# A change to a kernel

A Trainium2 kernel in raw Bass. Each change is traced through the code before it is run; then its result is given, and at the end why.

## The inputs

From the reference program:

~~~python
kernel_name = 'mk_seq_preln_d1_jaxref_r2_c3e78d'
~~~

The reference program's inputs, by name, type and shape:

~~~text
L0_attn_x: float32 [2, 8192, 512]
L0_attn_Wq: float32 [512, 512]
L0_attn_bq: float32 [512]
L0_attn_Wk: float32 [512, 512]
L0_attn_bk: float32 [512]
L0_attn_Wv: float32 [512, 512]
L0_attn_bv: float32 [512]
L0_attn_Wg1: float32 [512, 16]
L0_attn_bg1: float32 [16]
L0_attn_Wg2: float32 [16, 512]
L0_attn_bg2: float32 [512]
L0_ffn_router_w: float32 [64, 512]
L0_ffn_w_gate: float32 [64, 512, 384]
L0_ffn_w_up: float32 [64, 512, 384]
L0_ffn_w_down: float32 [64, 384, 512]
L0_ffn_ws_gate_up: float32 [512, 768]
L0_ffn_ws_down: float32 [384, 512]
~~~

## The kernel

This version passes the check below. Parts that the changes do not touch are left out, as marked.

~~~python
import math
from contextlib import ExitStack
import concourse.bass as bass
from concourse import mybir
ACT = mybir.ActivationFunctionType
ALU = mybir.AluOpType
AX = mybir.AxisListType
f32, f32r, bf16, i32 = mybir.dt.float32, mybir.dt.float32r, mybir.dt.bfloat16, mybir.dt.int32
P = 128
DIM = 512
KC = DIM // P
H, D = 16, 32
C = 64
# ... lines 14 to 17 left out
NTOK = BATCH * LEN
TB = 256
NT = TB // P
NCH = TB // C
NBLK = NTOK // TB
E, TOPK, CAP = 64, 8, 256
F = 384
FC = F // P
SLOTS = E * CAP
ST = CAP // P
# ... lines 28 to 30 left out
NEG = -3.0e38
NOWHERE = 32768
# ... lines 33 to 38 stand in the diff
           "X2Ta": 3, "X2Tb": 0, "RL": 1, "GU0": 2, "RLT": 3, "GU1": 0, "GU2": 1, "KTok0": 2, "KTok1": 0, "DK": 3,
           "DN0": 1, "DN1": 2}
JOBS = list(BANK_OF)
PROJECT = ["G1", "Qa", "G2a", "Qb", "G2b", "Ka", "Kb", "V0", "V1", "KTok0", "KTok1", "DK"]
class Event:
    def __init__(self, sem, n, early):
        self.sem, self.n, self.early = sem, n, early
    def after(self, block, k):
        return self.early + self.n * block + k + 1
class Turn:
    def __init__(self, pair, odd):
        self.pair, self.odd = pair, odd
    def value(self, event, k=None, back=0):
        k = event.n - 1 if k is None else k
        return self.pair * (2 * event.n) + event.after(self.odd - back, k)
    def next(self, n=1):
        return Turn(self.pair, self.odd + n)
    @property
    def buf(self):
        return self.odd % 2
def layer_kernel(nc, x, Wq, bq, Wk, bk, Wv, bv, Wg1, bg1, Wg2, bg2, router_w, w_gate, w_up, w_down,
                 ws_gate_up, ws_down, out):
    x_rows = x.rearrange("b l d -> (b l) d").rearrange("(n t p) d -> n p t d", t=NT, p=P)
    out_flat = out.rearrange("b l d -> (b l) d")
# ... lines 63 to 77 stand in the diff
            return ctx.enter_context(nc.sbuf_tensor(name, shape, dt))
        def sem(name):
            return ctx.enter_context(nc.semaphore(name))
        ident = sb("ident", [P, P])
# ... lines 82 to 90 stand in the diff
        wsgu = [sb(f"wsgu{i}", [P, KC, 2 * F], f32r) for i in "hl"]
        wsd = [sb(f"wsd{i}", [P, FC, DIM], f32r) for i in "hl"]
# ... lines 93 to 98 left out
        bvb = sb("bvb", [P, DIM])
        b1 = sb("b1", [GP, 1])
# ... lines 101 to 107 stand in the diff
        ve1 = sb("ve1", [P, NT])
        rs1 = sb("rs1", [P, NT])
        sh1 = sb("sh1", [P, NT])
        XN = sb("XN", [P, NT, DIM])
        XT = [sb(f"XT{i}", [P, KC, TB], f32r) for i in "hl"]
        z1 = sb("z1", [GP, TB])
        t1 = sb("t1", [GP, TB])
        s1 = sb("s1", [GP, TB])
        AL = sb("AL", [P, KC, TB])
        EX = sb("EX", [P, KC, TB])
# ... lines 118 to 124 left out
        S = sb("S", [P, KC, D])
        U = sb("U", [P, KC, D])
        R = sb("R", [P, NCH, KC, D])
        MX = [sb(f"MX{i}", [P, 8]) for i in range(2)]
        PR = [sb(f"PR{i}", [P, 8, C]) for i in range(2)]
# ... lines 130 to 143 left out
        PB = sb("PB", [P, NT, E])
        rsu = sb("rsu", [P, NT])
        rre = sb("rre", [P, NT])
        top = sb("top", [P, NT, 8])
# ... lines 148 to 162 stand in the diff
        bank = [ctx.enter_context(nc.psum_tensor(f"bank{i}", [P, 512], f32)) for i in range(GB)]
        sa = ctx.enter_context(nc.psum_tensor("sa", [P, 2, 512], f32))
        pt_bank = ctx.enter_context(nc.psum_tensor("pt_bank", [P, 512], f32))
        ot_bank = ctx.enter_context(nc.psum_tensor("ot_bank", [P, 512], f32))
        begun = sem("begun")
        consts_made = sem("consts_made")
# ... lines 169 to 175 stand in the diff
        w_low = sem("w_low")
        pool_chain = sem("pool_chain")
        pe_apart, dve_apart, pool_apart = (sem(f"{e}_apart") for e in ("pe", "dve", "pool"))
        primed = []
        def event(name, n=1):
            primed.append(Event(sem(name), n, n))
            return primed[-1]
# ... lines 183 to 190 stand in the diff
        xn_ready = event("xn_ready")
# ... lines 192 to 241 left out
        m_ready = event("m_ready")
# ... lines 243 to 249 stand in the diff
        hh_ready = event("hh_ready", 3)
# ... lines 251 to 254 left out
        READ = {"DK": (dk_used, 0), "G1": (g1_tanh, 1),
# ... lines 256 to 259 left out
                "RLT": (logits_shifted, 0), "GU0": (gu_ready, 0),
# ... lines 261 to 267 stand in the diff
            return [w[:, 0:chunks, i:i + TB] for i in range(0, width, TB)]
        stages = [QT[0], QT[1], KT[0], KT[1], QD, KD, V, X2, KTok, AL, EX]
        staged = []
        for w, src, chunks, width in ((wq, Wq, KC, DIM), (wk, Wk, KC, DIM), (wv, Wv, KC, DIM),
                                      (wsgu, ws_gate_up, KC, 2 * F), (wsd, ws_down, FC, DIM)):
# ... lines 273 to 284 left out
        def _(sp):
            def load_x(t):
                sp.dma_start(X[t.buf][:, :, :], x_rows[t.pair * 2 + t.odd, :, :, :]).then_inc(x_loaded.sem, 16)
            sp.wait_ge(begun, 1)
            load_x(Turn(0, 0))
            for (dst, _, _, src), come in zip(staged[:-1], piece_in):
                sp.dma_start(dst, src).then_inc(come, 16)
            sp.wait_ge(gate_clear, 1)
            sp.dma_start(wg1_f[:, :, 0:GH], Wg1.rearrange("(c p) n -> p c n", p=P)).then_inc(weights_in, 16)
            sp.dma_start(wg2[0:GH, :], Wg2).then_inc(weights_in, 16)
            sp.dma_start(rw, router_w).then_inc(weights_in, 16)
            for dst, src in ((bq4, bq), (bk4, bk), (b2, bg2)):
                sp.dma_start(dst[:, :], src.rearrange("(c p) -> p c", p=P)).then_inc(weights_in, 16)
# ... lines 298 to 305 stand in the diff
                    sp.dma_start(X[t.buf][:, :, :], x_rows[0, :, :, :]).then_inc(x_loaded.sem, 16)
                else:
                    load_x(Turn(t.pair, t.odd + 2))
                sp.wait_ge(rows_ready.sem, t.value(rows_ready))
# ... lines 310 to 315 stand in the diff
            end = NBLK // 2 - 1
            for odd in range(2):
                turn(Turn(end, odd), True)
# ... lines 319 to 324 stand in the diff
            def link(ins):
                links[0] += 1
                ins.then_inc(pool_chain, 1)
                pool.wait_ge(pool_chain, links[0])
            for ev in primed:
                pool.sem_inc(ev.sem, ev.early)
            pool.sem_inc(begun, 1)
# ... lines 332 to 338 stand in the diff
            link(nc.gpsimd.memset(causal[:, :], 0.0))
            for h in range(2):
                link(nc.gpsimd.affine_select(out=causal[h * C:(h + 1) * C, :], in_=causal[h * C:(h + 1) * C, :],
                                             compare_op=ALU.is_ge, fill=NEG, base=0, pattern=[[-1, C]],
                                             channel_multiplier=1))
            link(nc.gpsimd.memset(decay_mask[:, :], math.sqrt(D)))
            for h in range(2):
# ... lines 346 to 359 stand in the diff
            link(nc.gpsimd.memset(keep[:, 0:NBLK:NBLK // BATCH], 0.0))
            nc.gpsimd.memset(neg_half[:, :], -0.5).then_inc(consts_made, 1)
            pool.wait_ge(consts_made, 1)
# ... lines 363 to 371 left out
            def decayed_q(t):
# ... lines 373 to 376 left out
                nc.gpsimd.tensor_tensor(QD[:, :, :], QT[t.buf][:, :, :], EX[:, :, :], ALU.mult).then_inc(qd_half.sem, 1)
# ... lines 378 to 381 left out
                nc.gpsimd.tensor_tensor(first, first, bc(r, HC), ALU.mult).then_inc(qd_ready.sem, 1)
            def decayed_k(t):
# ... lines 384 to 387 left out
                apart(pool, pool_apart)
                nc.gpsimd.tensor_tensor(KD[:, :, :], KT[t.buf][:, :, :], AL[:, :, :], ALU.mult).then_inc(kd_half.sem, 1)
                pool.wait_ge(kd_half.sem, t.value(kd_half))
                apart(pool, pool_apart)
# ... lines 392 to 413 stand in the diff
                    for k in range(NT):
                        rstd2(t, k)
# ... lines 416 to 422 stand in the diff
                act.wait_ge(shift1_ready.sem, t.value(shift1_ready))
                act.wait_ge(xt_filled.sem, t.value(xt_filled, back=1))
                for k in range(NT):
                    ins = nc.scalar.activation(XN[:, k, :], X[t.buf][:, k, :], ACT.Identity, bias=sh1[:, k:k + 1],
                                               scale=rs1[:, k:k + 1])
                ins.then_inc(xn_ready.sem, 1)
# ... lines 429 to 434 left out
            def gate1(t):
                act.wait_ge(g1_filled.sem, t.value(g1_filled))
                act.wait_ge(s1_ready.sem, t.value(s1_ready, back=1))
                nc.scalar.activation(t1[:, :], bank_of("G1")[0:GP, 0:TB], ACT.Tanh, bias=b1h[:, :], scale=0.5).then_inc(g1_tanh.sem, 1)
                nc.scalar.activation(z1[:, :], bank_of("G1")[0:GP, 0:TB], ACT.Identity, bias=b1[:, :], scale=1.0).then_inc(g1_tanh.sem, 1)
# ... lines 440 to 459 left out
            def exp(t, u):
                b = u % 2
                act.wait_ge(max_ready.sem, t.value(max_ready, u))
                for j in range(8):
                    ins = nc.scalar.activation(PR[b][:, j, :], PR[b][:, j, :], ACT.Exp, bias=MX[b][:, j:j + 1], scale=1.0,
# ... lines 465 to 565 left out
        def _(pe):
            seen = []
            def take(job, t, jobs):
                at = jobs.index(job)
# ... lines 570 to 655 left out
            def scores(t, u):
                tile, half = divmod(u, 2)
                q, k, qd, kd = QT[t.buf], KT[t.buf], QD, KD
                def inter(rs):
                    for gl in range(2):
                        for cc in range(2):
                            at = (2 * tile + cc) * C
# ... lines 663 to 671 left out
                def intra():
                    for gl in range(2):
                        for cc in range(2):
                            at = (2 * tile + cc) * C
# ... lines 676 to 756 left out
            def turn_logits(t):
                b = take("RLT", t, JOBS)
                pe.wait_ge(lt_ready.sem, t.value(lt_ready))
                apart(pe, pe_apart)
                for tile in range(NT):
# ... lines 762 to 776 stand in the diff
                    for c in range(KC):
                        last = split_product(b[:, a * TB:(a + 1) * TB],
                                             both(wsgu, ALL, c, slice(a * F + m * P, a * F + (m + 1) * P)),
# ... lines 780 to 789 left out
            pe.wait_ge(consts_made, 1)
# ... lines 791 to 817 left out
            with pe.Fori(0, NBLK // 2) as pair:
                for odd in range(2):
# ... lines 820 to 866 left out
                    down(t, 1, (1, 2))
# ... lines 868 to 874 stand in the diff
                links[0] += 1
                t = links[1]
                dve.wait_ge(dve_chain, links[0] if t is None else t.pair * (2 * LINKS) + (START + t.odd * LINKS + links[0]))
            v = nc.vector
            def bc(ap, n):
                return ap.unsqueeze(2).to_broadcast([ap.shape[0], ap.shape[1], n])
            def mid(ap, n):
                return ap.unsqueeze(1).to_broadcast([ap.shape[0], n, ap.shape[1]])
            def segs(ap):
                return ap.rearrange("p c (s t) -> p (c s) t", t=HC)
            def norm1(t):
                dve.wait_ge(x_loaded.sem, t.value(x_loaded))
                for k in range(NT):
                    ins = v.bn_stats(st1[:, k, :], X[t.buf][:, k, :])
                link(ins)
                apart(dve, dve_apart)
                for k in range(NT):
                    ins = v.bn_aggr(mv1[:, k, :], st1[:, k, :])
                link(ins)
                v.tensor_scalar(ve1[:, :], mv1[:, :, 1], EPS, None, ALU.add).then_inc(var1_ready.sem, 1)
# ... lines 895 to 902 left out
            def decays(t):
# ... lines 904 to 907 left out
                for m in range(KC):
                    ins = v.tensor_tensor_scan(EX[:, m, :], EX[:, m, :], seg_start[:, :], 0.0, ALU.mult, ALU.add)
# ... lines 910 to 915 left out
            def inverse(t, m):
                ins = v.reciprocal(AL[:, m, :], AL[:, m, :])
# ... lines 918 to 927 left out
            def state(t, chunks):
                dve.wait_ge(dk_filled.sem, t.value(dk_filled))
                dve.wait_ge(ot_filled.sem, t.value(ot_filled, back=1))
                for c in chunks:
                    mid_f, end_f = FS[t.buf][:, :, c, 0], FS[t.buf][:, :, c, 1]
                    if c == 0:
                        ins = v.scalar_tensor_tensor(R[:, c, :, :], S[:, :, :], keep[:, bass.ds(t.pair * 2 + t.odd, 1)],
                                                     bc(mid_f, D), ALU.mult, ALU.mult)
                    else:
                        ins = v.tensor_tensor(R[:, c, :, :], S[:, :, :], bc(mid_f, D), ALU.mult)
# ... lines 938 to 940 left out
                    ins = v.tensor_tensor(U[:, :, :], R[:, c, :, :], dk, ALU.add)
# ... lines 942 to 998 left out
            def route_b(t):
# ... lines 1000 to 1004 left out
                for k in range(NT):
                    ins = v.max(top[:, k, :], PB[:, k, :])
                link(ins)
                apart(dve, dve_apart)
                for k in range(NT):
                    ins = v.match_replace(RP[:, k, :], top[:, k, :], PB[:, k, :], -1.0)
                link(ins)
                dve.wait_ge(pos_filled.sem, t.value(pos_filled, back=1))
                v.tensor_tensor(M[:, :, :], RP[:, :, :], PB[:, :, :], ALU.is_lt).then_inc(m_ready.sem, 1)
                dve.wait_ge(m_ready.sem, t.value(m_ready))
                link(v.tensor_tensor(PW[:, :, :], PB[:, :, :], M[:, :, :], ALU.mult))
                link(v.tensor_reduce(rsu[:, :], PW[:, :, :], AX.X, ALU.add))
                link(v.reciprocal(rre[:, :], rsu[:, :]))
# ... lines 1018 to 1041 stand in the diff
                v.tensor_tensor(XT[1][:, half, :], source.rearrange("p (a b) -> p a b", a=2),
                                XT[0][:, half, :].bitcast(f32), ALU.subtract).then_inc(ready.sem, 1)
# ... lines 1044 to 1049 left out
            def hidden(t, m):
# ... lines 1051 to 1054 left out
                v.scalar_tensor_tensor(WG[:, :], WG[:, :], 0.5, b[:, TB:2 * TB], ALU.mult, ALU.mult).then_inc(gu_ready.sem, 1)
            def hidden_low(t, m):
# ... lines 1057 to 1060 left out
                v.tensor_tensor(HT[1][:, m, :], WG[:, :], HT[0][:, m, :].bitcast(f32), ALU.subtract).then_inc(hl_ready.sem, 1)
            def total(t, k):
# ... lines 1063 to 1069 stand in the diff
            for i, (piece, high, low, _) in enumerate(staged):
                if i < len(piece_in):
                    dve.wait_ge(piece_in[i], 16)
                dve.wait_ge(w_high, i + 1)
                v.tensor_tensor(low, piece, high.bitcast(f32), ALU.subtract).then_inc(w_low, 1)
            dve.wait_ge(weights_in, 16 * WEIGHT_DMAS)
            dve.wait_ge(rw_ready, 1)
            v.tensor_tensor(rwT[1][:, :, :], bank[0][:, 0:KC * E].rearrange("p (a b) -> p a b", a=KC),
                            rwT[0][:, :, :].bitcast(f32), ALU.subtract).then_inc(w_low, 1)
# ... lines 1079 to 1094 left out
            with dve.Fori(0, NBLK // 2) as pair:
                for odd in range(2):
# ... lines 1097 to 1137 left out
                    xt_low(t.next(2))
                    route_b(t)
                    total(t, 0)
# ... lines 1141 to 1147 stand in the diff
            return ctx.enter_context(nc.sbuf_tensor(name, shape, dt))
# ... lines 1149 to 1155 stand in the diff
        XG = [sb(f"XG{i}", [P, ST, ROW + 1]) for i in range(2)]
        XH = [sb(f"XH{i}", [P, KC, CAP], f32r) for i in range(2)]
        XL = [sb(f"XL{i}", [P, KC, CAP], f32r) for i in range(2)]
        row_at = [sb(f"row_at{i}", [P, ST], i32) for i in range(2)]
        sum_at = sb("sum_at", [P, ST], i32)
# ... lines 1161 to 1166 left out
        HL = sb("HL", [P, FC, CAP], f32r)
# ... lines 1168 to 1170 left out
        def event(name, n=1):
# ... lines 1172 to 1182 stand in the diff
        gathered = [sem(f"rows_gathered{i}") for i in range(2)]
        sums_in = Event(sem("sums_gathered"), 16 * ST, 0)
        sums_out = Event(sem("sums_scattered"), 16 * ST, 0)
# ... lines 1186 to 1197 left out
        block = ctx.enter_context(nc.Block())
# ... lines 1199 to 1205 stand in the diff
                        sp.wait_ge(wl_ready.sem, split.value(wl_ready, (1, 3, 6)[i]))
                    sp.dma_start(WS[t.buf][:, i * WPART:(i + 1) * WPART].rearrange("p (c n) -> p c n", c=chunks),
                                 src.rearrange("e (c p) n -> e p c n", p=P)[e, :, :, :]).then_inc(w_in[t.buf], 16)
            for odd in range(2):
                load(Turn(0, odd), odd)
# ... lines 1211 to 1216 left out
            sp.wait_ge(w_in[0], 48 * (E // 2 + 1))
            sp.wait_ge(w_in[1], 48 * (E // 2))
        @block.gpsimd
        def _(pool):
            for ev in primed:
                pool.sem_inc(ev.sem, ev.early)
            pool.sem_inc(begun, 1)
            nc.gpsimd.memset(ident[:, :], 0.0).then_inc(ident_made, 1)
# ... lines 1225 to 1234 stand in the diff
                    nc.gpsimd.indirect_dma_start(
                        out=XG[t.buf][:, k, 0:ROW], out_offset=None, in_=norm_dram,
# ... lines 1237 to 1243 stand in the diff
                    nc.gpsimd.indirect_dma_start(
                        out=OG[:, k, :], out_offset=None, in_=out_flat,
                        in_offset=bass.IndirectOffsetOnAxis(ap=sum_at[:, k:k + 1], axis=0), bounds_check=NTOK - 1,
                        oob_is_err=False).then_inc(sums_in.sem, 16)
            def store_sums(t):
                for k in range(ST):
                    pool.wait_ge(sum_ready.sem, t.value(sum_ready, k))
                    apart(pool, pool_apart)
                    nc.gpsimd.indirect_dma_start(
                        out=out_flat, out_offset=bass.IndirectOffsetOnAxis(ap=sum_at[:, k:k + 1], axis=0),
                        in_=OG[:, k, :], in_offset=None, bounds_check=NTOK - 1,
# ... lines 1255 to 1263 stand in the diff
                    pool.wait_ge(xe_filled.sem, t.value(xe_filled))
# ... lines 1265 to 1275 stand in the diff
                for k in range(ST):
                    act.wait_ge(xe_filled.sem, t.value(xe_filled, k))
                    nc.scalar.activation(XH[t.buf][:, :, k * P:(k + 1) * P], bank[TURN[k]][:, :].rearrange("p (c s) -> p c s", c=KC),
                                         ACT.Copy).then_inc(xh_ready.sem, 1)
            def split_high(t, i):
                if i == 0:
                    act.wait_ge(w_in[t.buf], t.pair * 48 + 48 * (t.odd // 2 + 1))
                cols = PIECES[i]
                nc.scalar.activation(WH[t.buf][:, cols], WS[t.buf][:, cols], ACT.Copy).then_inc(wh_ready.sem, 1)
# ... lines 1285 to 1307 left out
        def _(pe):
# ... lines 1309 to 1317 left out
            with pe.Fori(0, E // 2) as pair:
                for odd in range(2):
# ... lines 1320 to 1322 left out
                    for m in range(FC):
                        pe.wait_ge(hf_ready.sem, t.value(hf_ready, m, back=1))
                        for a in range(2):
                            for c in range(KC):
                                at = a * WPART + c * F + m * P
# ... lines 1328 to 1334 left out
                    for m, k in ((0, 0), (1, 0), (0, 1), (1, 1), (2, 0), (2, 1)):
# ... lines 1336 to 1339 left out
                        at = 2 * WPART + m * DIM
                        high, low = HH[:, m, k * P:(k + 1) * P], HL[:, m, k * P:(k + 1) * P]
                        for i, (h, w) in enumerate(((high, WH), (high, WL), (low, WH))):
                            last = nc.tensor.matmul(bank[DOWN[k]][:, :], h, w[odd][:, at:at + DIM],
# ... lines 1344 to 1346 left out
        @block.vector
# ... lines 1348 to 1354 stand in the diff
            def take_weights(t):
                dve.wait_ge(gathered[t.buf], t.pair * (16 * ST) + 16 * ST * (t.odd // 2 + 1))
                v.tensor_copy(WC[t.buf][:, :], XG[t.buf][:, :, bass.ds(t.pair * 2 + (DIM + t.odd), 1)]
                              .rearrange("p k o -> p (k o)")).then_inc(wc_ready.sem, 1)
                dve.wait_ge(wc_ready.sem, t.value(wc_ready))
            def split_low(t, i):
                dve.wait_ge(wh_ready.sem, t.value(wh_ready, i))
                cols = PIECES[i]
                v.tensor_tensor(WL[t.buf][:, cols], WS[t.buf][:, cols], WH[t.buf][:, cols].bitcast(f32),
                                ALU.subtract).then_inc(wl_ready.sem, 1)
            def xl(t):
                for k in range(ST):
                    dve.wait_ge(xh_ready.sem, t.value(xh_ready, k))
                    part = slice(k * P, (k + 1) * P)
                    v.tensor_tensor(XL[t.buf][:, :, part], bank[TURN[k]][:, :].rearrange("p (c s) -> p c s", c=KC),
                                    XH[t.buf][:, :, part].bitcast(f32), ALU.subtract).then_inc(xl_ready.sem, 1)
            def hidden_low(t, m):
                dve.wait_ge(hh_ready.sem, t.value(hh_ready, m))
# ... lines 1373 to 1382 stand in the diff
                    for m in range(FC):
                        dve.wait_ge(gu_tanh.sem, t.value(gu_tanh, m))
                        b = bank[HID[m]]
                        v.scalar_tensor_tensor(WG[:, :], TG[:, :], 1.0, b[:, 0:CAP], ALU.add, ALU.mult).then_inc(wg_ready, 1)
                        dve.wait_ge(wg_ready, pair * 6 + (3 * odd + m + 1))
                        dve.wait_ge(hl_ready.sem, t.value(hl_ready, m, back=1))
                        v.scalar_tensor_tensor(HF[:, m, :], WG[:, :], 0.5, b[:, CAP:2 * CAP], ALU.mult,
                                               ALU.mult).then_inc(hf_ready.sem, 1)
                        dve.wait_ge(hf_ready.sem, t.value(hf_ready, m))
                        if m < 2:
                            split_low(t.next(), 2 * m)
                        hidden_low(t, m)
                        if m < 2:
                            split_low(t.next(), 2 * m + 1)
                    xl(t.next())
# ... lines 1398 to 1403 stand in the diff
                        v.scalar_tensor_tensor(OG[:, k, :], bank[DOWN[k]][:, :], WC[odd][:, k:k + 1], OG[:, k, :], ALU.mult,
                                               ALU.add).then_inc(sum_ready.sem, 1)
# ... lines 1406 to 1423 left out
~~~

## The check

Each version is built for the chip and then run in the instruction-level simulator with its race detector on. The run must end, and the outputs must be finite and agree with the reference within bounds. A version can fail by a data race, a semaphore race, a deadlock, NaN or inf, wrong values, a read of memory that it has not written, or a refusal by the build. The simulator fills memory that was never written with NaN and refuses most reads of bytes that still belong to an earlier tile. The race detector takes semaphore waits and drains, with what follows from them, as order. Queue order serves between TensorE's matmuls and transposes, except in the row-tile case below; on another engine it does not order a compute instruction's write after an earlier compute instruction's read, whatever the distance. It also counts as data races, when nothing orders them, two engines on one PSUM bank and 32-partition quadrant, reads included; two matmuls from different row tiles of one tiling mode into one bank and quadrant; and two Pool instructions in which different Q7 cores both read or both write the same 16 partitions, the cores being counted from each operand's start partition. A wait on an engine's compute instruction covers its earlier compute instructions. Most reads of SBUF or PSUM bytes last written under another tensor's name are refused, padding included.

## Change 1, to the kernel above

~~~diff
--- before.py
+++ after.py
@@ -33,6 +33,8 @@
 GB = 4
 WPART = KC * F
 WCOLS = 3 * WPART
+AHEAD = 3
+EARLY = (slice(0, AHEAD + 1), slice(AHEAD + 1, E))
 PIECES = ([slice(i * WPART // 2, (i + 1) * WPART // 2) for i in range(4)]
           + [slice(2 * WPART + i * DIM, 2 * WPART + (i + 1) * DIM) for i in range(FC)])
 BANK_OF = {"G1": 0, "Qa": 1, "G2a": 2, "Qb": 3, "G2b": 0, "Ka": 1, "Kb": 2, "ATr0": 3, "V0": 0, "V1": 1, "ATr1": 2,
@@ -63,15 +65,16 @@
     out_rows = out_flat.rearrange("(n t p) d -> n p t d", t=NT, p=P)
     norm_dram = nc.dram_tensor("norm_rows", (NTOK, ROW), f32, kind="Internal").ap()
     norm_rows = norm_dram.rearrange("(n t p) d -> n p t d", t=NT, p=P)
-    table_dram = nc.dram_tensor("slot_tokens", (SLOTS, 1), i32, kind="Internal").ap()
+    counts_dram = nc.dram_tensor("token_counts", (E * NBLK, TB), bf16, kind="Internal").ap()
+    ends_dram = nc.dram_tensor("block_ends", (E, NBLK), f32, kind="Internal").ap()
     with nc.allow_non_contiguous_dma(reason="small weights and per-row pieces"):
         phase_tokens(nc, x_rows, Wq, bq, Wk, bk, Wv, bv, Wg1, bg1, Wg2, bg2, router_w,
-                     ws_gate_up, ws_down, out_rows, norm_rows, table_dram)
-        phase_experts(nc, w_gate, w_up, w_down, out_flat, norm_dram, table_dram)
+                     ws_gate_up, ws_down, out_rows, norm_rows, counts_dram, ends_dram)
+        phase_experts(nc, w_gate, w_up, w_down, out_flat, norm_dram, counts_dram, ends_dram)
 def apart(engine, done):
     engine.sem_inc(done, 1)
 def phase_tokens(nc, x_rows, Wq, bq, Wk, bk, Wv, bv, Wg1, bg1, Wg2, bg2, router_w, ws_gate_up,
-                 ws_down, out_rows, norm_rows, table_dram):
+                 ws_down, out_rows, norm_rows, counts_dram, ends_dram):
     ctx = ExitStack()
     with ctx:
         def sb(name, shape, dt=f32):
@@ -82,9 +85,7 @@
         causal = sb("causal", [P, C])
         decay_mask = sb("decay_mask", [P, P])
         seg_start = sb("seg_start", [P, TB])
-        before = sb("before", [P, P], bf16)
-        ones_b = sb("ones_b", [P, P], bf16)
-        slot_base = sb("slot_base", [P, E])
+        upto = sb("upto", [P, TB], bf16)
         neg_half = sb("neg_half", [P, NT])
         keep = sb("keep", [P, NBLK + 1])
         wq, wk, wv = ([sb(f"{n}{i}", [P, KC, DIM], f32r) for i in "hl"] for n in ("wq", "wk", "wv"))
@@ -101,7 +102,6 @@
         b1h = sb("b1h", [GP, 1])
         b2 = sb("b2", [P, KC])
         b2h = sb("b2h", [P, KC])
-        nowhere = sb("nowhere", [P, SLOTS // P], i32)
         X = [sb(f"X{i}", [P, NT, DIM]) for i in range(2)]
         st1 = sb("st1", [P, NT, 6])
         mv1 = sb("mv1", [P, NT, 2])
@@ -148,15 +148,8 @@
         RP = sb("RP", [P, NT, E])
         M = sb("M", [P, NT, E], bf16)
         PW = sb("PW", [P, NT, E])
-        PO = sb("PO", [P, NT, E])
-        VA = sb("VA", [P, NT, E])
-        T1 = sb("T1", [P, NT, E])
-        T2 = sb("T2", [P, NT, E])
-        carry = sb("carry", [P, E])
-        key8 = sb("key8", [P, NT, 8])
-        slot8 = sb("slot8", [P, NT, 8], i32)
-        tokf = sb("tokf", [P, NT])
-        toki = sb("toki", [P, NT], i32)
+        CT = [sb(f"CT{i}", [E, TB], bf16) for i in range(2)]
+        ends = sb("ends", [E, NBLK + 1])
         TG = sb("TG", [P, TB])
         WG = sb("WG", [P, TB])
         HT = [sb(f"HT{i}", [P, FC, TB], f32r) for i in "hl"]
@@ -169,7 +162,7 @@
         consts_done = sem("consts_done")
         gate_clear = sem("gate_clear")
         weights_in = sem("weights_in")
-        table_clear = sem("table_clear")
+        ends_stored = sem("ends_stored")
         rw_turned = sem("rw_turned")
         rw_ready = sem("rw_ready")
         w_high = sem("w_high")
@@ -183,8 +176,7 @@
         x_loaded = event("x_loaded", 16)
         rows_stored = event("rows_stored", 16)
         out_stored = event("out_stored", 16)
-        scattered = Event(sem("scattered"), 16 * TOPK * NT, 0)
-        slots_used = event("slots_used")
+        counts_stored = event("counts_stored", 16)
         var1_ready = event("var1_ready")
         rstd1_ready = event("rstd1_ready")
         shift1_ready = event("shift1_ready")
@@ -243,7 +235,7 @@
         rows_ready = event("rows_ready")
         pos_filled = event("pos_filled")
         pos_used = event("pos_used")
-        slots_ready = event("slots_ready")
+        counts_ready = event("counts_ready")
         gu_filled = event("gu_filled", 3)
         gu_tanh = event("gu_tanh", 3)
         gu_ready = event("gu_ready", 3)
@@ -261,7 +253,7 @@
                 "GU1": (gu_ready, 1), "GU2": (gu_ready, 2), "DN0": (out_ready, 0), "DN1": (out_ready, 1)}
         XT_BANK = (sa[:, 0, :], pt_bank[:, :])
         S_COLS, A_COLS = slice(0, 4 * C), slice(4 * C, 8 * C)
-        POS_COLS = slice(2 * P, 2 * P + 3 * E)
+        COUNTS = ot_bank[0:E, 2 * P:2 * P + TB]
         def bank_of(job):
             return bank[BANK_OF[job]]
         def pieces_of(w, chunks, width):
@@ -298,8 +290,7 @@
             sp.dma_start(b1[0:GH, :], bg1.rearrange("(p o) -> p o", o=1)).then_inc(weights_in, 16)
             sp.dma_start(bvb[:, :], bv.rearrange("(o n) -> o n", o=1).to_broadcast([P, DIM])).then_inc(weights_in, 16)
             load_x(Turn(0, 1))
-            sp.wait_ge(consts_made, 1)
-            sp.dma_start(table_dram.rearrange("(p c) o -> p (c o)", p=P), nowhere[:, :]).then_inc(table_clear, 16)
+            block_counts = counts_dram.rearrange("(e n) t -> n e t", n=NBLK)
             def turn(t, last):
                 sp.wait_ge(x2_ready.sem, t.value(x2_ready))
                 if last:
@@ -310,6 +301,8 @@
                 sp.dma_start(norm_rows[t.pair * 2 + t.odd, :, :, :], XR[:, :, :]).then_inc(rows_stored.sem, 16)
                 sp.wait_ge(out_ready.sem, t.value(out_ready))
                 sp.dma_start(out_rows[t.pair * 2 + t.odd, :, :, :], X2[:, :, :]).then_inc(out_stored.sem, 16)
+                sp.wait_ge(counts_ready.sem, t.value(counts_ready))
+                sp.dma_start(block_counts[t.pair * 2 + t.odd, :, :], CT[t.buf][:, :]).then_inc(counts_stored.sem, 16)
             with sp.Fori(0, NBLK // 2 - 1) as pair:
                 for odd in range(2):
                     turn(Turn(pair, odd), False)
@@ -319,6 +312,10 @@
             sp.wait_ge(x_loaded.sem, 16 * (NBLK + 3))
             sp.wait_ge(rows_stored.sem, 16 * (NBLK + 1))
             sp.wait_ge(out_stored.sem, 16 * (NBLK + 1))
+            sp.wait_ge(counts_stored.sem, 16 * (NBLK + 1))
+            sp.wait_ge(pos_used.sem, NBLK + 1)
+            sp.dma_start(ends_dram, ends[:, 1:NBLK + 1]).then_inc(ends_stored, 16)
+            sp.wait_ge(ends_stored, 16)
         @block.gpsimd
         def _(pool):
             links = [0]
@@ -332,7 +329,6 @@
             nc.gpsimd.memset(wg1_f, 0.0)
             nc.gpsimd.memset(wg2[:, :], 0.0)
             nc.gpsimd.memset(b1[:, :], 0.0).then_inc(gate_clear, 1)
-            link(nc.gpsimd.memset(nowhere[:, :], NOWHERE))
             link(nc.gpsimd.memset(ident[:, :], 0.0))
             link(nc.gpsimd.affine_select(out=ident[:, :], in_=ident[:, :], compare_op=ALU.not_equal, fill=1.0,
                                          base=0, pattern=[[-1, P]], channel_multiplier=1))
@@ -346,14 +342,9 @@
                 link(nc.gpsimd.affine_select(out=decay_mask[h * C:(h + 1) * C, :],
                                              in_=decay_mask[h * C:(h + 1) * C, :], compare_op=ALU.is_gt,
                                              fill=0.0, base=0, pattern=[[0, 2], [1, C]], channel_multiplier=-1))
-            link(nc.gpsimd.memset(before[:, :], 1.0))
-            link(nc.gpsimd.affine_select(out=before[:, :], in_=before[:, :], compare_op=ALU.is_gt, fill=0.0,
+            link(nc.gpsimd.memset(upto[:, :], 1.0))
+            link(nc.gpsimd.affine_select(out=upto[:, 0:P], in_=upto[:, 0:P], compare_op=ALU.is_ge, fill=0.0,
                                          base=0, pattern=[[1, P]], channel_multiplier=-1))
-            link(nc.gpsimd.memset(ones_b[:, :], 1.0))
-            link(nc.gpsimd.iota(slot_base[:, :], pattern=[[2, E]], base=0, channel_multiplier=0,
-                                allow_small_or_imprecise_dtypes=True))
-            link(nc.gpsimd.iota(tokf[:, :], pattern=[[P, NT]], base=0, channel_multiplier=1,
-                                allow_small_or_imprecise_dtypes=True))
             link(nc.gpsimd.memset(seg_start[:, :], 0.0))
             link(nc.gpsimd.memset(seg_start[:, :].rearrange("p (s t) -> p s t", t=HC)[:, :, 0:1], 1.0))
             link(nc.gpsimd.memset(keep[:, :], 1.0))
@@ -392,22 +383,10 @@
                 first = KD[:, :, :].rearrange("p c (n s) -> p (c n) s", s=C)[:, :, 0:HC]
                 m = FS[t.buf][:, :, :, 0].rearrange("p c n -> p (c n)")
                 nc.gpsimd.tensor_tensor(first, first, bc(m, HC), ALU.mult).then_inc(kd_ready.sem, 1)
-            def scatter(t):
-                pool.wait_ge(slots_ready.sem, t.value(slots_ready))
-                apart(pool, pool_apart)
-                for tile in range(NT):
-                    for k in range(TOPK):
-                        nc.gpsimd.indirect_dma_start(
-                            out=table_dram, out_offset=bass.IndirectOffsetOnAxis(ap=slot8[:, tile, k:k + 1], axis=0),
-                            in_=toki[:, tile:tile + 1], in_offset=None, bounds_check=SLOTS - 1,
-                            oob_is_err=False).then_inc(scattered.sem, 16)
-                pool.wait_ge(scattered.sem, t.value(scattered))
-                pool.sem_inc(slots_used.sem, 1)
             rstd1(Turn(0, 0))
             decayed_q(Turn(0, 0))
             decayed_k(Turn(0, 0))
             rstd1(Turn(0, 1))
-            pool.wait_ge(table_clear, 16)
             with pool.Fori(0, NBLK // 2) as pair:
                 for odd in range(2):
                     t = Turn(pair, odd)
@@ -416,7 +395,6 @@
                     rstd1(t.next(2))
                     decayed_k(t.next())
                     decayed_q(t.next())
-                    scatter(t)
         @block.scalar
         def _(act):
             def normalise(t):
@@ -762,15 +740,11 @@
                     last = nc.tensor.transpose(b[:, tile * E:(tile + 1) * E], LT[:, tile * P:(tile + 1) * P], ident[0:E, 0:E])
                 last.then_inc(rlt_filled.sem, 1)
             def positions(t):
-                b = ot_bank[:, POS_COLS]
                 pe.wait_ge(m_ready.sem, t.value(m_ready))
                 pe.wait_ge(pos_used.sem, t.value(pos_used, back=1))
                 pe.wait_ge(ot_evac.sem, t.value(ot_evac))
-                nc.tensor.matmul(b[:, 0:E], before[:, :], M[:, 0, :], start=True, stop=True)
-                nc.tensor.matmul(b[:, E:2 * E], ones_b[:, :], M[:, 0, :], start=True, stop=False)
-                nc.tensor.matmul(b[:, E:2 * E], before[:, :], M[:, 1, :], start=False, stop=True)
-                nc.tensor.matmul(b[:, 2 * E:3 * E], ones_b[:, :], M[:, 0, :], start=True, stop=False)
-                nc.tensor.matmul(b[:, 2 * E:3 * E], ones_b[:, :], M[:, 1, :], start=False, stop=True).then_inc(pos_filled.sem, 1)
+                nc.tensor.matmul(COUNTS[:, :], M[:, 0, :], upto[:, :], start=True, stop=False)
+                nc.tensor.matmul(COUNTS[:, P:TB], M[:, 1, :], upto[:, 0:P], start=False, stop=True).then_inc(pos_filled.sem, 1)
             def gate_up(t, m):
                 b = take(f"GU{m}", t, JOBS)
                 for a in range(2):
@@ -868,7 +842,7 @@
                     positions(t)
         @block.vector
         def _(dve):
-            LINKS = 47
+            LINKS = 39
             links = [0, None]
             def link(ins):
                 ins.then_inc(dve_chain, 1)
@@ -1018,24 +992,13 @@
                 v.tensor_tensor(XR[:, :, DIM:ROW], PW[:, :, :], bc(rre[:, :], E), ALU.mult).then_inc(rows_ready.sem, 1)
             def route_c(t):
                 dve.wait_ge(pos_filled.sem, t.value(pos_filled))
-                b = ot_bank[:, POS_COLS]
-                link(v.tensor_tensor(PO[:, :, :], b[:, 0:NT * E].rearrange("p (a b) -> p a b", a=NT), mid(carry[:, :], NT), ALU.add))
-                v.tensor_tensor(carry[:, :], carry[:, :], b[:, NT * E:(NT + 1) * E], ALU.add).then_inc(pos_used.sem, 1)
-                v.scalar_tensor_tensor(VA[:, :, :], PO[:, :, :], float(CAP), M[:, :, :], ALU.is_lt, ALU.mult)
-                link(v.tensor_scalar(T1[:, :, :], PO[:, :, :], float(P), float(P * P - 1), ALU.is_ge, ALU.mult))
-                link(v.scalar_tensor_tensor(T2[:, :, :], PO[:, :, :], float(P), T1[:, :, :], ALU.mult, ALU.subtract))
-                link(v.tensor_tensor(T1[:, :, :], T2[:, :, :], mid(slot_base[:, :], NT), ALU.add))
-                link(v.tensor_scalar(T2[:, :, :], T1[:, :, :], -1.0, float(NOWHERE), ALU.mult, ALU.add))
-                link(v.tensor_tensor(T1[:, :, :], T2[:, :, :], VA[:, :, :], ALU.mult))
+                dve.wait_ge(pos_used.sem, t.value(pos_used, back=1))
+                dve.wait_ge(counts_stored.sem, t.value(counts_stored, back=2))
                 apart(dve, dve_apart)
-                for k in range(NT):
-                    ins = v.max(key8[:, k, :], T1[:, k, :])
-                link(ins)
-                dve.wait_ge(slots_used.sem, t.value(slots_used, back=1))
-                v.tensor_copy(toki[:, :], tokf[:, :])
-                v.tensor_scalar(slot8[:, :, :], key8[:, :, :], -1.0, float(NOWHERE), ALU.mult, ALU.add).then_inc(slots_ready.sem, 1)
-                dve.wait_ge(slots_ready.sem, t.value(slots_ready))
-                link(v.tensor_scalar(tokf[:, :], tokf[:, :], float(TB), None, ALU.add))
+                before = ends[:, bass.ds(t.pair * 2 + t.odd, 1)]
+                v.tensor_scalar(CT[t.buf][:, :], COUNTS, before, float(CAP), ALU.add, ALU.min).then_inc(counts_ready.sem, 1)
+                v.tensor_tensor(ends[:, bass.ds(t.pair * 2 + (t.odd + 1), 1)], COUNTS[:, TB - 1:TB], before,
+                                ALU.add).then_inc(pos_used.sem, 1)
             def low_part(filled, ready, t, k, source):
                 dve.wait_ge(filled.sem, t.value(filled, k))
                 half = slice(2 * k, 2 * k + 2)
@@ -1063,7 +1026,7 @@
                 dve.wait_ge(dn_filled.sem, t.value(dn_filled, k))
                 v.tensor_tensor(X2[:, k, :], bank_of(f"DN{k}")[:, :], X2[:, k, :], ALU.add).then_inc(out_ready.sem, 1)
             v.memset(sa[:, :, :], 0.0)
-            v.memset(carry[:, :], 0.0)
+            v.memset(ends[:, :], 0.0)
             v.memset(S[:, :, :], 0.0).then_inc(consts_done, 1)
             dve.wait_ge(consts_done, 1)
             dve.wait_ge(consts_made, 1)
@@ -1141,7 +1104,7 @@
                     total(t, 1)
                     route_c(t)
                     assert links[0] == LINKS, links[0]
-def phase_experts(nc, w_gate, w_up, w_down, out_flat, norm_dram, table_dram):
+def phase_experts(nc, w_gate, w_up, w_down, out_flat, norm_dram, counts_dram, ends_dram):
     ctx = ExitStack()
     with ctx:
         def sb(name, shape, dt=f32):
@@ -1149,7 +1112,18 @@
         def sem(name):
             return ctx.enter_context(nc.semaphore(name))
         ident = sb("ident2", [P, P])
-        tokens = sb("tokens", [P, ST * (E + 2)], i32)
+        tokens = sb("tokens", [P, E + AHEAD, ST], i32)
+        ENDS = sb("ENDS", [P, E, NBLK])
+        PAST = sb("PAST", [P, E, NBLK], bf16)
+        slot_no = sb("slot_no", [P, ST])
+        first_row = sb("first_row", [P, E + AHEAD])
+        blocks = sb("blocks", [P, E + AHEAD, ST])
+        count_rows = sb("count_rows", [P, E + AHEAD, ST], i32)
+        first_token = sb("first_token", [P, E + AHEAD, ST])
+        count_at = [sb(f"count_at{i}", [P, ST], i32) for i in range(2)]
+        CR = [sb(f"CR{i}", [P, ST, TB], bf16) for i in range(2)]
+        BELOW = sb("BELOW", [P, ST, TB], bf16)
+        in_block = sb("in_block", [P, ST])
         WS = [sb(f"WS{i}", [P, WCOLS]) for i in range(2)]
         WH = [sb(f"WH{i}", [P, WCOLS], f32r) for i in range(2)]
         WL = [sb(f"WL{i}", [P, WCOLS], f32r) for i in range(2)]
@@ -1172,11 +1146,19 @@
             primed.append(Event(sem(name), n, n))
             return primed[-1]
         ident_made = sem("ident_made")
-        table_in = sem("table_in")
-        pool_apart = sem("pool_apart2")
+        ends_in = [sem(f"ends_in{i}") for i in range(2)]
+        slots_numbered = sem("slots_numbered")
+        rows_known = sem("rows_known")
+        list_chain = sem("list_chain")
+        pool_apart, dve_apart = sem("pool_apart2"), sem("dve_apart2")
         cleared = sem("cleared")
         begun = sem("begun2")
         w_in = [sem(f"expert_weights_in{i}") for i in range(2)]
+        count_at_ready = event("count_at_ready")
+        counts_in = Event(sem("counts_gathered"), 16 * ST, 0)
+        below_ready = event("below_ready")
+        in_block_ready = event("in_block_ready")
+        listed = event("listed")
         row_at_ready = event("row_at_ready")
         sum_at_ready = event("sum_at_ready")
         wc_ready = event("wc_ready")
@@ -1199,7 +1181,10 @@
         @block.sync
         def _(sp):
             sp.wait_ge(begun, 1)
-            sp.dma_start(tokens[:, 0:ST * E], table_dram.rearrange("(p c) o -> p (c o)", p=P)).then_inc(table_in, 16)
+            for i, experts in enumerate(EARLY):
+                row = ends_dram[experts, :].rearrange("e n -> (e n)").rearrange("(o n) -> o n", o=1)
+                sp.dma_start(ENDS[:, experts, :].rearrange("p e n -> p (e n)"),
+                             row.to_broadcast([P, row.shape[1]])).then_inc(ends_in[i], 16)
             def load(t, e, split=None):
                 for i, (src, chunks) in enumerate(((w_gate, KC), (w_up, KC), (w_down, FC))):
                     if split:
@@ -1225,10 +1210,25 @@
             pool.wait_ge(ident_made, 1)
             nc.gpsimd.affine_select(out=ident[:, :], in_=ident[:, :], compare_op=ALU.not_equal, fill=1.0,
                                     base=0, pattern=[[-1, P]], channel_multiplier=1).then_inc(ident_made, 1)
-            pool.wait_ge(table_in, 16)
+            nc.gpsimd.iota(slot_no[:, :], pattern=[[P, ST]], base=0, channel_multiplier=1,
+                           allow_small_or_imprecise_dtypes=True).then_inc(slots_numbered, 1)
+            nc.gpsimd.iota(first_row[:, :], pattern=[[NBLK, E + AHEAD]], base=0, channel_multiplier=0,
+                           allow_small_or_imprecise_dtypes=True).then_inc(slots_numbered, 1)
             pool.wait_ge(cleared, 1)
+            def gather_counts(t):
+                nc.gpsimd.tensor_copy(count_at[t.buf][:, :], count_rows[:, bass.ds(t.pair * 2 + t.odd, 1), :]
+                                      .rearrange("p o k -> p (o k)")).then_inc(count_at_ready.sem, 1)
+                pool.wait_ge(count_at_ready.sem, t.value(count_at_ready))
+                apart(pool, pool_apart)
+                for k in range(ST):
+                    nc.gpsimd.indirect_dma_start(
+                        out=CR[t.buf][:, k, :], out_offset=None, in_=counts_dram,
+                        in_offset=bass.IndirectOffsetOnAxis(ap=count_at[t.buf][:, k:k + 1], axis=0),
+                        bounds_check=E * NBLK - 1, oob_is_err=False).then_inc(counts_in.sem, 16)
             def gather_rows(t):
-                nc.gpsimd.tensor_copy(row_at[t.buf][:, :], tokens[:, bass.ds(t.pair * (2 * ST) + t.odd * ST, ST)]).then_inc(row_at_ready.sem, 1)
+                pool.wait_ge(listed.sem, t.value(listed))
+                nc.gpsimd.tensor_copy(row_at[t.buf][:, :], tokens[:, bass.ds(t.pair * 2 + t.odd, 1), :]
+                                      .rearrange("p o k -> p (o k)")).then_inc(row_at_ready.sem, 1)
                 pool.wait_ge(row_at_ready.sem, t.value(row_at_ready))
                 apart(pool, pool_apart)
                 for k in range(ST):
@@ -1237,7 +1237,8 @@
                         in_offset=bass.IndirectOffsetOnAxis(ap=row_at[t.buf][:, k:k + 1], axis=0), bounds_check=NTOK - 1,
                         oob_is_err=False).then_inc(gathered[t.buf], 16)
             def gather_sums(t):
-                nc.gpsimd.tensor_copy(sum_at[:, :], tokens[:, bass.ds(t.pair * (2 * ST) + t.odd * ST, ST)]).then_inc(sum_at_ready.sem, 1)
+                nc.gpsimd.tensor_copy(sum_at[:, :], tokens[:, bass.ds(t.pair * 2 + t.odd, 1), :]
+                                      .rearrange("p o k -> p (o k)")).then_inc(sum_at_ready.sem, 1)
                 pool.wait_ge(sum_at_ready.sem, t.value(sum_at_ready))
                 apart(pool, pool_apart)
                 for k in range(ST):
@@ -1255,9 +1256,14 @@
                         oob_is_err=False).then_inc(sums_out.sem, 16)
                 pool.wait_ge(sums_out.sem, t.value(sums_out))
                 apart(pool, pool_apart)
+            pool.wait_ge(rows_known, 1)
+            gather_counts(Turn(0, 0))
+            gather_counts(Turn(0, 1))
             gather_rows(Turn(0, 0))
+            gather_counts(Turn(0, 2))
             gather_sums(Turn(0, 0))
             gather_rows(Turn(0, 1))
+            pool.wait_ge(rows_known, 2)
             with pool.Fori(0, E // 2) as pair:
                 for odd in range(2):
                     t = Turn(pair, odd)
@@ -1265,11 +1271,13 @@
                     pool.wait_ge(wc_ready.sem, t.value(wc_ready))
                     pool.wait_ge(gathered[t.buf], t.pair * (16 * ST) + 16 * ST)
                     gather_rows(Turn(pair, odd + 2))
+                    gather_counts(Turn(pair, odd + AHEAD))
                     store_sums(t)
                     gather_sums(t.next())
             pool.wait_ge(gathered[0], 16 * ST * (E // 2 + 1))
             pool.wait_ge(gathered[1], 16 * ST * (E // 2 + 1))
             pool.wait_ge(sums_in.sem, 16 * ST * (E + 1))
+            pool.wait_ge(counts_in.sem, 16 * ST * (E + AHEAD))
         @block.scalar
         def _(act):
             def xh(t):
@@ -1348,7 +1356,36 @@
         def _(dve):
             v = nc.vector
             wg_ready = sem("wg_ready")
-            v.memset(tokens[:, ST * E:], NOWHERE)
+            def link(ins, so_far):
+                ins.then_inc(list_chain, 1)
+                dve.wait_ge(list_chain, so_far)
+            def find_blocks(i, so_far):
+                experts, n = EARLY[i], EARLY[i].stop - EARLY[i].start
+                dve.wait_ge(ends_in[i], 16)
+                dve.wait_ge(slots_numbered, 2)
+                apart(dve, dve_apart)
+                for k in range(ST):
+                    link(v.tensor_scalar(PAST[:, experts, :], ENDS[:, experts, :], slot_no[:, k:k + 1], None, ALU.is_le),
+                         so_far + 2 * k + 1)
+                    link(v.tensor_reduce(blocks[:, experts, k], PAST[:, experts, :], AX.X, ALU.add), so_far + 2 * k + 2)
+                v.tensor_scalar(first_token[:, experts, :], blocks[:, experts, :], float(TB), None, ALU.mult)
+                v.tensor_tensor(count_rows[:, experts, :], blocks[:, experts, :],
+                                first_row[:, experts].unsqueeze(2).to_broadcast([P, n, ST]), ALU.add).then_inc(rows_known, 1)
+            def list_tokens(t):
+                dve.wait_ge(counts_in.sem, t.value(counts_in))
+                for k in range(ST):
+                    ins = v.tensor_scalar(BELOW[:, k, :], CR[t.buf][:, k, :], slot_no[:, k:k + 1], None, ALU.is_le)
+                ins.then_inc(below_ready.sem, 1)
+                dve.wait_ge(below_ready.sem, t.value(below_ready))
+                v.tensor_reduce(in_block[:, :], BELOW[:, :, :], AX.X, ALU.add).then_inc(in_block_ready.sem, 1)
+                dve.wait_ge(in_block_ready.sem, t.value(in_block_ready))
+                at = bass.ds(t.pair * 2 + t.odd, 1)
+                v.tensor_tensor(tokens[:, at, :].rearrange("p o k -> p (o k)"), in_block[:, :],
+                                first_token[:, at, :].rearrange("p o k -> p (o k)"), ALU.add).then_inc(listed.sem, 1)
+            for i in range(2):
+                v.memset(CR[i][:, :, :], 0.0)
+            v.memset(count_rows[:, E:, :], NOWHERE)
+            v.memset(first_token[:, E:, :], float(NOWHERE))
             v.memset(OG[:, :, :], 0.0)
             v.memset(XG[1][:, :, :], 0.0)
             v.memset(XG[0][:, :, :], 0.0).then_inc(cleared, 1)
@@ -1373,10 +1410,15 @@
                 if m == 0:
                     dve.wait_ge(dn_filled.sem, t.value(dn_filled, back=1))
                 v.tensor_tensor(HL[:, m, :], HF[:, m, :], HH[:, m, :].bitcast(f32), ALU.subtract).then_inc(hl_ready.sem, 1)
+            find_blocks(0, 0)
+            for e in range(2):
+                list_tokens(Turn(0, e))
             for i in range(len(PIECES)):
                 split_low(Turn(0, 0), i)
+            list_tokens(Turn(0, 2))
             xl(Turn(0, 0))
             take_weights(Turn(0, 0))
+            find_blocks(1, 2 * ST)
             with dve.Fori(0, E // 2) as pair:
                 for odd in range(2):
                     t = Turn(pair, odd)
@@ -1398,6 +1440,7 @@
                     for i in range(4, len(PIECES)):
                         split_low(t.next(), i)
                     take_weights(t.next())
+                    list_tokens(t.next(AHEAD))
                     dve.wait_ge(sums_in.sem, t.value(sums_in))
                     for k in range(ST):
                         dve.wait_ge(dn_filled.sem, t.value(dn_filled, k))
~~~

### Trace

1. The diff in order.
   - Constants: AHEAD = 3, EARLY = experts 0..3 and 4..63.
   - DRAM: the token table becomes `counts_dram` (bf16, E·NBLK rows of 256) and `ends_dram`.
   - Phase 1 buffers: `upto` replaces `before`, `ones_b` and `slot_base`. `CT` (two buffers) and `ends` replace the slot arithmetic.
   - Phase 1 semaphores: `counts_ready`, `counts_stored` and `ends_stored` come; `scattered`, `slots_*` and `table_clear` go.
   - PSUM: `COUNTS` is ot_bank partitions 0..63, columns 256..511.
   - SP stores CT each turn and `ends` at the end. Pool loses `scatter`. PE issues two count matmuls. DVE gets a new `route_c`, with LINKS 47 to 39.
   - Phase 2: ENDS, PAST, blocks, count_rows, first_token, count_at, CR, BELOW and in_block; `gather_counts`, `find_blocks`, `list_tokens`; `tokens` becomes [P, 67, 2].

2. Count matmuls. `upto` keeps 1 where column ≥ partition, in columns 0..127, and is all ones in 128..255. The first matmul gives inclusive counts of tile 0, then its total. The second adds tile 1's inclusive counts to columns 128..255 with start=False. The first matmul set those bits, so the second accumulates. Output is 256 fp32, inside one bank. Columns 0..127 see only a stop=False matmul; the Trainium skill's PSUM page says `last_mm` has no effect beyond an ordinary flag.

3. Does `route_c` order itself? It waits `pos_filled`, then `pos_used` back=1, so `ends[:, t]` has landed before its use as `before`. CT and column t+1 are then written, and the second instruction increments `pos_used`. PE waits for `pos_used` back=1 before the next counts, and that wait also covers the earlier CT read. Column 0 is cleared by `v.memset(ends...)` under `consts_done`. M is rewritten only after `pos_filled` back=1. There is one PSUM operand per instruction, and bf16 goes only to SBUF. The counts are integers clipped at 256, exact in bf16.

4. LINKS: the removed `link` calls are PO, T1, T2, T1, T2, T1, the max group and tokf, eight in all. 47 − 8 = 39 agrees.

5. CT reuse: `counts_stored` back=2 gives 32·pair + 16·odd. At t=2 that is 32, the priming 16 plus one store. Could store 1 supply it instead of store 0? SP issues store 1 without a wait of its own on `counts_stored`, though two DMAs on the SP queue share the semaphore. The DMA page warns of two DMAs in flight on one semaphore on hardware. The question stays open until step 10.

6. End of phase 1: `counts_stored` ≥ 16·(NBLK+1) is priming plus NBLK stores. `pos_used` ≥ NBLK+1 is likewise complete, so the `ends` DMA reads finished columns, and `ends_stored` is waited for. Removing `scatter` drops Pool's `slots_ready` wait; Pool's next turn starts with `rstd2`, whose body is not printed, so nothing is concluded against it. SP's new `counts_ready` wait comes after load_x(t+2), so it does not starve DVE.

7. Block search. `blocks` counts block ends ≤ slot, and `count_rows` = e·NBLK + blocks. For an unfilled slot, blocks = NBLK: the row is the next expert's, or out of bounds for expert 63, where CR keeps finite old data. `first_token` = NTOK, so the row gather is out of bounds, as intended. For a filled slot, `in_block` counts inclusive counts ≤ slot, which is the token's offset. Slots p + 128k match the earlier layout. The tail entries 64..66 hold 32768, beyond either bound. PAST is reused for k=1 only after the linked reduce.

8. Who writes first? CR, the `count_rows` tail and the `first_token` tail are cleared before `cleared`, which Pool awaits. `first_token` for experts 0..3 precedes the `rows_known` increment on DVE. Experts 4 onward are used only after `rows_known` ≥ 2. `slot_no` and `first_row` come under `slots_numbered` ≥ 2. BELOW and in_block are protected by the `below_ready` and `in_block_ready` waits. Is CR overwritten while read? gather_counts(2) follows listed(0). In the loop gather_counts(t+3) follows listed(t+2), which covers list_tokens(t+1), the last reader of that buffer. The same chain frees `count_at`.

9. Deadlock and bounds. Prologue: find_blocks(0) releases gathers 0 and 1. list_tokens(0) releases gather_rows(0) and gather 2. list_tokens(1) releases gather_rows(1), then find_blocks(1) releases the loop. At t=0 gather_rows(2) needs listed(2), made in the prologue. gather_counts(3) is issued before store_sums(0) blocks, so DVE's list_tokens(3) proceeds. A middle trip, t=31: gather_rows(33) needs listed(33), made at t=30. The last, t=63: gather_rows(65) needs listed(65), made at t=62; gather 66 uses index 66 of 67. Final `counts_in` = 32·67 agrees. No cycle appears.

10. `counts_in` is one semaphore with early 0 and 32 per expert. Gathers 0 and 1 are issued back to back, and list_tokens(0) waits for only 32. Can gather 1 supply part of it? By the DMA page on hardware, yes. `gathered` is split by buffer, which sharpens the doubt. Against it stands `x_loaded`: load_x(0,0) and load_x(0,1) sit on SP with no completion wait between them, and norm1(0) waits for 16 + 16 = 32 while load 1 also increments it. That printed pattern is accepted by the check, which points to one queue's DMA increments being taken in order. It answers step 5 directly, since both are on SP. For Pool's indirect DMAs it is only suggestive. In steady state one count gather is outstanding, because gather t+3 follows listed(t+2).

11. Space: the major phase 2 tensors are about 110 KiB of weights plus smaller tiles. The added ENDS is 16 KiB and PAST 8 KiB, and CR, BELOW and the other tables are at most a few KiB each, so they are no threat.

12. Arithmetic, bounds, LINKS and slot progress all hold. The riskiest new access is DVE's read of `CR[0]` under `dve.wait_ge(counts_in.sem, t.value(counts_in))` with gather 1 in flight. It rests on queue-ordered increments, as `x_loaded` does. The forecast is a pass, with a semaphore race as the main alternative.

Verdict before the run: it passes the check (chance of passing: 60 in 100).

### Result

The version failed with a semaphore race.

~~~text
SemaphoreRace: DVE (I-4234) waits for semaphore $209 counts_gathered >= 32, which can be met by Pool (I-3591) (incremented it to 16), Pool (I-3594) (incremented it to 32) and also by Pool (I-3600) (incremented it to 48), Pool (I-3603) (incremented it to 64): on hardware the wait may pass after either.
~~~

## Trying a fix

Step 10 raised this fault: DVE's wait for `counts_gathered` >= 32 counts gather 0 (16, 32), but gather 1 (48, 64) is ordered after neither. One semaphore per `CR` buffer separates them. Step 5's `counts_stored` has the same hardware doubt, so SP orders each store after the last.

~~~diff
--- before.py
+++ after.py
@@ -303,4 +303,5 @@
                 sp.dma_start(out_rows[t.pair * 2 + t.odd, :, :, :], X2[:, :, :]).then_inc(out_stored.sem, 16)
                 sp.wait_ge(counts_ready.sem, t.value(counts_ready))
+                sp.wait_ge(counts_stored.sem, t.value(counts_stored, back=1))
                 sp.dma_start(block_counts[t.pair * 2 + t.odd, :, :], CT[t.buf][:, :]).then_inc(counts_stored.sem, 16)
             with sp.Fori(0, NBLK // 2 - 1) as pair:
@@ -1156,5 +1157,5 @@
         w_in = [sem(f"expert_weights_in{i}") for i in range(2)]
         count_at_ready = event("count_at_ready")
-        counts_in = Event(sem("counts_gathered"), 16 * ST, 0)
+        counts_in = [sem(f"counts_gathered{i}") for i in range(2)]
         below_ready = event("below_ready")
         in_block_ready = event("in_block_ready")
@@ -1225,5 +1226,5 @@
                         out=CR[t.buf][:, k, :], out_offset=None, in_=counts_dram,
                         in_offset=bass.IndirectOffsetOnAxis(ap=count_at[t.buf][:, k:k + 1], axis=0),
-                        bounds_check=E * NBLK - 1, oob_is_err=False).then_inc(counts_in.sem, 16)
+                        bounds_check=E * NBLK - 1, oob_is_err=False).then_inc(counts_in[t.buf], 16)
             def gather_rows(t):
                 pool.wait_ge(listed.sem, t.value(listed))
@@ -1278,5 +1279,6 @@
             pool.wait_ge(gathered[1], 16 * ST * (E // 2 + 1))
             pool.wait_ge(sums_in.sem, 16 * ST * (E + 1))
-            pool.wait_ge(counts_in.sem, 16 * ST * (E + AHEAD))
+            pool.wait_ge(counts_in[0], 16 * ST * (E // 2 + 2))
+            pool.wait_ge(counts_in[1], 16 * ST * (E // 2 + 1))
         @block.scalar
         def _(act):
@@ -1373,5 +1375,5 @@
                                 first_row[:, experts].unsqueeze(2).to_broadcast([P, n, ST]), ALU.add).then_inc(rows_known, 1)
             def list_tokens(t):
-                dve.wait_ge(counts_in.sem, t.value(counts_in))
+                dve.wait_ge(counts_in[t.buf], t.pair * (16 * ST) + 16 * ST * (t.odd // 2 + 1))
                 for k in range(ST):
                     ins = v.tensor_scalar(BELOW[:, k, :], CR[t.buf][:, k, :], slot_no[:, k:k + 1], None, ALU.is_le)
~~~

Each buffer's next gather follows the `listed` increment of its last reader, hence the wait. Gathers 0 to 66 give 34 even and 33 odd ones, so the final counts are 1088 and 1056. SP's added wait is met by the priming 16 at turn 0 and afterwards by the previous store, so no cycle arises. One more semaphore is needed. The remaining risk is a later fault that the first one hid. Chance of passing: 82 in 100.

The patched version passed the check.

The run confirms that one semaphore per buffer clears the race; it was not run on a chip. The patch cures the fault and keeps `AHEAD`. SP's added wait, which no run tested alone, makes SP wait on `counts_stored` for the last count store before it issues the next. `load_x(Turn(0, 0))` and `load_x(Turn(0, 1))` share `x_loaded` with no completion wait on SP between them.

## Why change 1 failed

An increment that a wait does not count is safe when ordered after the wait or after the counted increments; gather 1's are ordered after neither. The Trainium skill's DMA page says why: a DMA's 16 engines finish independently. Before the change there were no count gathers, and the row gathers had a semaphore per buffer. On trn2 that page reports stale data from this sharing, so `BELOW` could use rows of `CR[0]` that have not landed.

The trace in hindsight. Step 10 found the place and cited the DMA page, then set it aside. It inferred from `x_loaded` that increments of one queue are taken in order. That pattern is two plain loads on SP; the blamed increments come from Pool's indirect DMAs. The step itself called the inference "only suggestive", yet step 12 rested the pass on it. The author's `gathered[t.buf]`, one semaphore per buffer for Pool gathers, was the better precedent.

Nothing orders a DMA's increments across engines on SP either, and why the checker accepts `x_loaded` is not settled here. Step 5's doubt about `counts_stored` was "answered" by the same inference. The patched version orders those stores, but its pass does not show that the added wait was needed for the check.

Step 10 also missed a second overlap: gather 2 follows only `listed` of expert 0, so it can be in flight with gather 1 while DVE waits for 64. The patched version separates these two as well.

To carry over. When a change double-buffers indirect gathers on Pool, count how many can be in flight on one semaphore at each wait, prologue included; if a later gather can supply the count, the wait proves nothing about the earlier one. An accepted pattern of plain SP loads does not carry over.
